# A change to a kernel

A Trainium2 kernel in Tile. Each change is traced through the code before it is run; then its result is given, and at the end why.

## The kernel

This version passes the check below. Parts that the changes do not touch are left out, as marked.

~~~python
import math
from contextlib import ExitStack
from functools import partial
import concourse.bass as bass
import concourse.tile as tile
from concourse import mybir
from concourse.ap import dram_disjoint_views
from concourse._compat import with_exitstack
F32 = mybir.dt.float32
I32 = mybir.dt.int32
BF16 = mybir.dt.bfloat16
AF = mybir.ActivationFunctionType
OP = mybir.AluOpType
AX = mybir.AxisListType
ET = mybir.EngineType
PSUM = bass.MemoryType.PSUM
DRAM = bass.MemoryType.DRAM
P = 128
# ... lines 19 to 21 left out
LOB = 17
OFF = 2048
LOM = (1 << LOB) - 1
ROW = 9
GB = 4
# ... lines 27 to 32 left out
CG = 16
@with_exitstack
def gnn_ffn_kernel(
    ctx: ExitStack, tc: tile.TileContext,
    x, src, dst, edge_attr, Wq, bq, Wk, bk, Wv, bv, Wo, bo, Wa, ba, Ws, bs, out,
):
    nc = tc.nc
    N, D = x.shape
    E = src.shape[0]
    H = edge_attr.shape[1]
    DK = D // H
    KC = D // P
    GE = Wa.shape[1]
# ... lines 46 to 68 stand in the diff
    nc.vector.tensor_copy(part, part_i)
    ident = ctile([P, P], "ident")
# ... lines 71 to 82 stand in the diff
    over_i = ctile([1, 1], "over_i", I32)
    def on_all(a, start, n):
        return bass.AP(tensor=a.tensor, offset=a.offset + start, ap=[[0, P], [1, n]])
    def gather(dst_t, table, idx):
        nc.gpsimd.indirect_dma_start(
            out=dst_t, out_offset=None, in_=table,
            in_offset=bass.IndirectOffsetOnAxis(ap=idx, axis=0))
    ow = ctx.enter_context(tc.tile_pool(name="ow", bufs=1))
    wo = ctile([P, KC, D], "wo", pool=ow)
    wq = ctile([P, KC, D], "wq", pool=ow)
    S3 = (0, 32, 64)
    ones3 = ctile([65, P], "ones3", BF16, pool=ow)
    nc.vector.memset(ones3, 1.0)
    bq3 = ctile([65, D], "bq3", BF16, pool=ow)
    bo3 = ctile([66, D], "bo3", BF16, pool=ow)
    some3 = [ctile([P, 66], f"some{i}", pool=ow) for i in range(2)]
    for t in some3:
        nc.vector.memset(t, 0.0)
        for i in S3:
# ... lines 102 to 124 stand in the diff
        nc.vector.tensor_tensor(ov[:, :, 0, :], av[:, :, 0, :], av[:, :, 1, :], op=OP.min)
        nc.vector.tensor_tensor(ov[:, :, 1, :], av[:, :, 0, :], av[:, :, 1, :], op=OP.max)
    def flip_rows(a, o, m):
        av, ov = a.rearrange("p (h m) -> p h m", m=m), o.rearrange("p (h m) -> p h m", m=m)
        h = m // 2
# ... lines 130 to 138 stand in the diff
            nonlocal cur
            for i, (f, l) in enumerate(todo):
                f(v[cur], v[1 - cur], l)
                cur = 1 - cur
                tick(len(todo) - 1 - i)
        def falling(n):
            return [(sort_rows, 1 << j) for j in range(n - 1, -1, -1)]
        nlb = nl.bit_length() - 1
        steps(lv, [st_ for k in range(1, nlb + 1)
                   for st_ in [(flip_rows, 1 << k)] + falling(k - 1)])
        for d in range(1, nh.bit_length()):
            for j0 in range(0, nj, 4):
# ... lines 151 to 202 stand in the diff
        alt_i = ctile([P, 1], "alt_i", I32, pool=sp)
# ... lines 204 to 233 stand in the diff
        def nrows(b):
            return min(P, N - b * P)
# ... lines 236 to 242 stand in the diff
            wkv[nm] = ctile([P, KC, D], "w" + nm, pool=wp)
            nc.sync.dma_start(wkv[nm], w.rearrange("(c p) n -> p c n", p=P))
        bk3 = ctile([65, D], "bk3", BF16, pool=wp)
        def load_row(row):
            t = np2.tile([65, D], F32, tag="row", name="row", bufs=2)
            nc.gpsimd.memset(t, 0.0)
            for i in S3:
                nc.sync.dma_start(t[i:i + 1], row.rearrange("(o n) -> o n", o=1))
# ... lines 251 to 268 stand in the diff
            jk = np2.tile([P, D], F32, tag="jk", name="jk", bufs=1)
            nc.scalar.activation(jk[:r], xts[b][:r], AF.Copy, scale=-1.0 / D,
                                 accum_out=mean[:r, b:b + 1])
# ... lines 272 to 282 stand in the diff
            r = nrows(b)
            xn = np2.tile([P, D], F32, tag="xn", name="xn", bufs=4)
            xt = xts.pop(b)
            nc.sync.dma_start(xx_d[b * P:b * P + r, :D], xt[:r])
            nc.scalar.activation(xn[:r], xt[:r], AF.Identity, bias=shft[:r, b:b + 1],
                                 scale=rstd[:r, b:b + 1])
            nc.sync.dma_start(xx_d[b * P:b * P + r, D:], xn[:r])
            return xn
        def turn(b, xn):
            r = nrows(b)
            pt = nps.tile([P, KC, P], F32, tag="tr", name="tr")
            for c in range(KC):
                nc.tensor.transpose(pt[:, c, :r], xn[:r, c * P:(c + 1) * P], ident[:r, :r])
# ... lines 296 to 310 stand in the diff
                    xnT[b + 1] = turn(b + 1, xn.pop(b + 1))
                    yield
                kvt = np2.tile([P, 2 * D], F32, tag="kvt", name="kvt", bufs=6)
                for i, nm_ in enumerate("kv"):
                    pm = nps.tile([P, D], F32, tag="mm", name="pm", bufs=4)
                    for c in range(KC):
                        nc.tensor.matmul(pm[:r], xnT[b][:, c, :r], wkv[nm_][:, c, :],
                                         start=(c == 0), stop=(i == 1 and c == KC - 1))
                        if c < KC - 1 or i == 0:
                            yield
# ... lines 321 to 344 stand in the diff
        eg = eg_cm.__enter__()
        full = edge_attr[:(P - 1) * CE].rearrange("(p c) h -> p c h", c=CE)
        rec_v = rec_d[1:].rearrange("(p c) k -> p c k", p=P)
        dfull = dst[:(P - 1) * CE].rearrange("(p c) -> p c", c=CE)
        def load_edges(c0):
            c1 = min(c0 + CB, CE)
            bt = eg.tile([P, CB, H], F32, tag="bt", name="bt")
            dt_ = eg.tile([P, CB], I32, tag="dt", name="dt")
# ... lines 353 to 356 left out
            for p0, p1 in PARTS:
                nc.sync.dma_start(bt[p0:p1, :c1 - c0], full[p0:p1, c0:c1])
                nc.sync.dma_start(dt_[p0:p1, :c1 - c0], dfull[p0:p1, c0:c1])
            if last:
                r0 = (P - 1) * CE + c0
# ... lines 362 to 364 left out
                    "(p c) -> p c", p=1))
            return bt, dt_, c0, c1
        def load_step(s, w):
            wn = eg.tile([P, 2, GE], F32, tag="wn", name="wn")
# ... lines 369 to 375 stand in the diff
            if N < NP:
                nc.sync.dma_start(xx_d[N:], zr[:NP - N])
            nc.sync.dma_start(rec_d[0:1, :], zr[0:1, :ROW])
            yield
            chunks = list(range(0, CE, CB))
            cur = load_edges(chunks[0])
            for i in range(6):
                yield
            for i in range(len(chunks)):
                nxt = load_edges(chunks[i + 1]) if i + 1 < len(chunks) else None
                for _ in range(5):
                    yield
                bt, dt_, c0, c1 = cur
                R = eg.tile([P, CB, ROW], F32, tag="R", name="R")
                nc.scalar.copy(R[:, :c1 - c0, 1:], bt[:, :c1 - c0])
                nc.gpsimd.tensor_copy(R.bitcast(I32)[:, :c1 - c0, 0], dt_[:, :c1 - c0])
                nc.sync.dma_start(rec_v[:, c0:c1], R[:, :c1 - c0])
                cur = nxt
# ... lines 394 to 396 left out
            bqt = load_row(bq)
            bor = ctile([1, D], "bor", pool=wp)
            nc.sync.dma_start(bor, bo.rearrange("(o n) -> o n", o=1))
            bv3 = ctile([P, KC, 66], "bv3", pool=wp)
            nc.gpsimd.memset(bv3, 0.0)
            bvc = ctile([P, KC], "bvc", pool=wp)
            with nc.allow_non_contiguous_dma(reason="a small vector"):
                nc.sync.dma_start(bvc, bv.rearrange("(c p) -> p c", p=P))
            one3 = ctile([1, 66], "one3", pool=wp)
# ... lines 406 to 410 left out
            for s, (w, b_) in enumerate(((Wa, ba), (Ws, bs))):
                for p_ in range(2):
                    c = 2 * s + p_
                    cl = slice(c * R2, (c + 1) * R2)
                    with nc.allow_non_contiguous_dma(reason="a few columns of small matrices"):
                        for f0, col in ((0, 0), (2, 35)):
                            fr = slice(4 * p_ + f0, 4 * p_ + f0 + 2)
                            wc = w[0, :, col:col + 2].rearrange("o i -> i o")
                            nc.sync.dma_start(w0[fr, c * P:(c + 1) * P], wc[:, :P])
                            nc.sync.dma_start(
                                w0[fr, NC4 * P + c * R2:NC4 * P + (c + 1) * R2], wc[:, P:])
                        wc = w[2, 100:102, :].rearrange("o i -> i o")
                        nc.sync.dma_start(w2[:, c, 2 * c:2 * c + 2], wc[:P])
                        nc.sync.dma_start(w2[cl, NC4, 2 * c:2 * c + 2], wc[P:])
                        for l, bt in ((0, b0), (1, b1)):
                            bc = b_[l].rearrange("(p n) -> p n", n=1)
                            nc.sync.dma_start(bt[:, c:c + 1], bc[:P])
                            nc.sync.dma_start(bt[cl, NC4:], bc[P:])
                        nc.sync.dma_start(b2[:, c, :], on_all(b_, 2 * GE + 100, 2))
                    yield
            for _ in range(6):
                yield
            pb = nps.tile([P, D], F32, tag="tr", name="pb")
            for c in range(KC):
                nc.tensor.matmul(pb[:66], bv3[:, c, :], wo[:, c, :], start=(c == 0), stop=False)
# ... lines 436 to 442 stand in the diff
                for ic, (i0, ni) in enumerate(((0, P), (P, R2))):
                    nc.tensor.transpose(pt[ic][:ni, :P], wn[:, 0, i0:i0 + ni], ident)
                    nc.tensor.transpose(pt[ic][:ni, P:GE], wn[:R2, 1, i0:i0 + ni], ident[:R2, :R2])
                nc.scalar.copy(w1mm[s], pt[0][:, :P])
                for p_ in range(2):
                    c = 2 * s + p_
                    cl = slice(c * R2, (c + 1) * R2)
                    nc.scalar.copy(w1ml[c][:, cl], pt[0][:, P:GE])
# ... lines 451 to 459 stand in the diff
            count[1] += units
            while count[1] >= 1:
                count[1] -= 1
# ... lines 463 to 556 stand in the diff
            nc.gpsimd.memset(cap[:, bl[0]:bl[-1] + 1], float(c))
        dm_i = ctile([1, NB], "dm_i", I32, pool=sp)
        nc.vector.tensor_scalar(dm_i, pk_i[0:1, :NB], LOB, None, op0=OP.logical_shift_right)
        dm = ctile([1, NB], "dm", pool=sp)
        nc.vector.tensor_scalar(dm, dm_i, -1.0, 63.0, op0=OP.mult, op1=OP.add)
# ... lines 562 to 570 stand in the diff
        over = nc.values_load(over_i[0:1, 0:1], min_val=0, max_val=1,
                              skip_runtime_bounds_check_because="it is the result of a comparison")
    main = dict(reuse_waits="tile")
    ap_ = ctx.enter_context(tc.tile_pool(name="ap", bufs=2, **main))
    kvp = ctx.enter_context(tc.tile_pool(name="kvp", bufs=11, **main))
    o2 = ctx.enter_context(tc.tile_pool(name="o2", bufs=1, **main))
    ops = ctx.enter_context(tc.tile_pool(name="ops", bufs=2, space=PSUM, **main))
    def decode(kg, first, C, f0, t, nbuf, ids=None):
        kgi = kg.bitcast(I32)
        fl = ap_.tile([P, first + C], I32, tag="fl" + t, name="fl", bufs=min(nbuf, 2))
        nc.vector.tensor_scalar(fl, kgi, LOB, None, op0=OP.logical_shift_right)
        if ids is not None:
            nc.vector.tensor_copy(f0, fl[:, 0:1])
            nc.vector.tensor_scalar(ids, fl[:, 0:1], float(-OFF), None, op0=OP.add)
        neg = ap_.tile([P, C], F32, tag="neg" + t, name="neg", bufs=nbuf)
        nc.vector.tensor_scalar(neg, fl[:, first:], f0, NEG, op0=OP.not_equal, op1=OP.mult)
        eid = ap_.tile([P, C], I32, tag="eid" + t, name="eid", bufs=nbuf)
        nc.vector.tensor_scalar(eid, kgi[:, first:], LOM, None, op0=OP.bitwise_and)
        return neg, eid
    turn_ = [0, 0]
    assert CG * H <= P
    pp = ops.tile([P, 2 * P], F32, tag="pp", name="pp", bufs=1)
    def softmax(lg, rec, neg, m0):
        n = lg.shape[1]
        nc.vector.scalar_tensor_tensor(lg, lg, SCALE, rec[:, :, 1:], op0=OP.mult, op1=OP.add)
        nc.vector.tensor_tensor(lg, lg, neg[:, :, None].to_broadcast([P, n, H]), op=OP.add)
# ... lines 597 to 602 left out
        nc.vector.tensor_tensor(lg, lg, m[:, None, :].to_broadcast([P, n, H]), op=OP.subtract)
# ... lines 604 to 607 left out
        nc.scalar.copy(p_ps, lg)
        cor = None
        if m0 is not None:
            cor = ap_.tile([P, H], F32, tag="cor", name="cor", bufs=3)
            nc.vector.tensor_tensor(cor, m0, m, op=OP.subtract)
            nc.scalar.activation(cor, cor, AF.Exp)
        return m, cor, p_ps
    def total(lg, cor, den0):
        den = ap_.tile([P, H], F32, tag="den", name="den", bufs=3)
        nc.vector.tensor_reduce(den, lg.rearrange("p c h -> p h c"), AX.X, OP.add)
        if cor is not None:
            nc.vector.tensor_tensor(den0, den0, cor, op=OP.mult)
            nc.vector.tensor_tensor(den, den, den0, op=OP.add)
        return den
    def heads(t):
# ... lines 623 to 625 left out
        nc.vector.tensor_tensor(y, y, heads(p_y), op=OP.add)
    def divide(y, sums, den, p_y):
        turn_[0] ^= 1
        some = some3[turn_[0]]
# ... lines 630 to 640 left out
    def project(xg, s_):
        pt = ops.tile([P, KC, P], F32, tag="tr", name="tr", bufs=1)
# ... lines 643 to 650 left out
        nc.tensor.matmul(q, ones3, bq3, start=False, stop=True)
# ... lines 652 to 665 left out
    def attend_out(y, some, xg, x1, mv):
        pt = ops.tile([P, KC, P], F32, tag="tr", name="tr", bufs=1)
# ... lines 668 to 679 left out
        nc.tensor.matmul(pm, sT, bo3, start=False, stop=True)
# ... lines 681 to 684 left out
        st = o2.tile([P, 6], F32, tag="st", name="st", bufs=2)
        nc.vector.bn_stats(st, x1)
        nc.vector.bn_aggr(mv, st)
    def alu(x1, mv, n):
# ... lines 689 to 697 left out
        xn = o2.tile([P, GB, P], F32, tag="xn", name="xn")
# ... lines 699 to 709 left out
        nm = o2.tile([P, GB, 4], F32, tag="nm", name="nm")
# ... lines 711 to 722 left out
        pf = ops.tile([P, D], F32, tag="tr", name="pf", bufs=1)
# ... lines 724 to 762 left out
        py = ops.tile([P, D], F32, tag="mm", name="py")[:, :GB * 8].rearrange(
            "p (j s k) -> p j s k", s=2, k=4)
# ... lines 765 to 807 left out
    st = {}
# ... lines 809 to 813 left out
        st[b] = dict(kg=kg)
    def read_keys(b):
        C = CAP[ORDER[b]]
        t, nbuf = ("0", 1) if b == 0 else ("", LA + 3)
        f0 = ap_.tile([P, 1], F32, tag="f0", name="f0")
        neg, eid = decode(st[b]["kg"], 1, C, f0, t, nbuf, ids=nid[:, b:b + 1])
        rec = ap_.tile([P, C, ROW], F32, tag="rec" + t, name="rec", bufs=min(nbuf, LA + 2))
        st[b].update(neg=neg, rec=rec, eid=eid)
# ... lines 822 to 848 left out
    def run(g):
        while alus and g in alus and g is not alus[0]:
            run(alus[0])
        for _ in g:
# ... lines 853 to 856 left out
    def group_end(g, n):
        x1, mv, _ = groups[g]
        for _ in alu(x1, mv, n):
            yield
        for _ in range(4):
# ... lines 862 to 874 left out
    def part_end(b, i, parts, p_y, cor, den):
# ... lines 876 to 890 left out
        some = divide(y, y if i else heads(p_y), den, p_y)
# ... lines 892 to 895 left out
        x1, mv, _ = groups[g]
        for _ in attend_out(y, some, s_["xg"], x1[:, b - g], mv[:, b - g]):
# ... lines 898 to 902 left out
    waiting = []
    def sums(b, i, parts, dot, cor, p_ps, kvs, n_):
# ... lines 905 to 915 left out
        going.append(ends[b])
    with tc.manual_schedule(engines={ET.PE, ET.Activation, ET.DVE, ET.Pool}):
# ... lines 918 to 923 left out
        run(project(st[0]["xg"], st[0]))
        for b in range(NB):
            C = CAP[ORDER[b]]
            s_ = st[b]
# ... lines 928 to 930 left out
            for i in range(parts):
# ... lines 932 to 935 left out
                for s in range(s0, s1, 2):
                    n = min(2, s1 - s)
                    kvt = kvp.tile([P, 2, 2 * D], F32, tag="kv", name="kv")
                    for k in range(n):
                        gather(kvt[:, k, :], kv_d, rec[:, s + k, 0:1].bitcast(I32))
                    kvs.append((kvt, n, s - s0))
# ... lines 942 to 948 left out
                    if s == s0 + 2 and i == 0 and b + 1 < NB:
                        pj = project(st[b + 1]["xg"], st[b + 1])
# ... lines 951 to 960 left out
                waiting.append(partial(sums, b, i, parts, dot, cor, p_ps, kvs, n_))
            if b + 1 < NB:
                run(pj)
        for f in waiting:
# ... lines 965 to 992 stand in the diff
        s_ = {}
        run(project(xg, s_))
        q = s_["q"]
# ... lines 996 to 1001 left out
        rounds = nc.values_load(
            nr_i[0:1, 0:1], min_val=1, max_val=-(-E // CG),
            skip_runtime_bounds_check_because="no node has more edges than there are")
        with tc.For_i(0, rounds, 1):
            nc.vector.tensor_scalar(pc, pc, 1.0, float(NK - CG), op0=OP.add, op1=OP.min)
            kg = ap_.tile([P, CG], F32, tag="kg", name="kgg", bufs=3)
            gather(kg, words, pc)
            nc.vector.tensor_scalar(pc, pc, float(CG - 1), None, op0=OP.add)
            neg, eid = decode(kg, 0, CG, f0, "", LA + 3)
            rec = ap_.tile([P, CG, ROW], F32, tag="rec", name="recg", bufs=LA + 2)
            for s in range(CG):
                gather(rec[:, s, :], rec_d, eid[:, s:s + 1])
            dot = ap_.tile([P, CG, H], F32, tag="dot", name="dotg", bufs=2)
            kvs = []
            for s in range(0, CG, 2):
                kvt = kvp.tile([P, 2, 2 * D], F32, tag="kv", name="kvg")
                for i in range(2):
                    gather(kvt[:, i, :], kv_d, rec[:, s + i, 0:1].bitcast(I32))
                kvs.append((kvt, 2, s))
# ... lines 1021 to 1025 left out
            p_y = ops.tile([P, D], F32, tag="p_y", name="p_yg")
            for kvt, n, s in kvs:
                weigh(kvt, n, dot, p_ps, s, False)
                for j in range(n):
                    nc.tensor.matmul(p_y, ident, kvt[:, j, D:], start=(s + j == 0),
                                     stop=(s + j == CG - 1))
            add_to(y, p_y, cor)
        some = divide(y, y, den, ops.tile([P, D], F32, tag="p_y", name="p_yr"))
        mv = o2.tile([P, GB, 2], F32, tag="mv", name="mv", bufs=2)
        x1 = o2.tile([P, GB, D], F32, tag="x1", name="x1", bufs=2)
        run(attend_out(y, some, xg, x1[:, 0], mv[:, 0]))
# ... lines 1037 to 1045 stand in the diff
    import numpy as _np
    import concourse.bacc as _bacc
    import concourse.tile as _tile
    from concourse import mybir as _mybir
# ... lines 1050 to 1052 left out
    for name in _INS:
        a = _np.ascontiguousarray(inputs[name])
        arrays[f"in_{name}_dram"] = a
        args.append(nc.dram_tensor(f"in_{name}_dram", a.shape, _mybir.dt.from_np(a.dtype), kind="ExternalInput").ap())
    shape = inputs["x"].shape
    args.append(nc.dram_tensor("out_0_dram", shape, _mybir.dt.float32, kind="ExternalOutput").ap())
# ... lines 1059 to 1062 left out
~~~

## The check

Each version is built for the chip and then run in the instruction-level simulator with its race detector on. The run must end, and the outputs must be finite and agree with the reference within bounds. A version can fail by a data race, a semaphore race, a deadlock, NaN or inf, wrong values, a read of memory that it has not written, or a refusal by the build. The simulator fills memory that was never written with NaN and refuses most reads of bytes that still belong to an earlier tile. Tile gives a tile its slot at its first write; tiles of one tag take their slots in the order in which the code first writes them, while other ready work may be reordered; a deadlock over slots is found when the kernel is built.

## Change 1, to the kernel above

~~~diff
--- before.py
+++ after.py
@@ -46,23 +46,26 @@
     assert D == 512 and H == 8 and GE == 160
     NB = -(-N // P)
     NP = NB * P
+    LASTR = N - (NB - 1) * P
     CE = -(-E // P)
     REM = E - (P - 1) * CE
     LO = 1024
     NK = P * LO
+    Q = E + N
+    XR = Q // LO + 1
     assert 0 < REM <= CE and CE + NB <= LO and NB <= 64 and P * CE < LOM and NP + OFF < (1 << 14)
+    assert XR + 16 <= P and 0 < LASTR < P
     assert len(CAP) == NB and sorted(ORDER) == list(range(NB)) and N > (NB - 1) * P
     SCALE = 1.0 / math.sqrt(DK)
     PARTS = ((0, 112), (112, P - 1))
-    LASTR = N - (NB - 1) * P
     const = ctx.enter_context(tc.tile_pool(name="const", bufs=1))
     dram = ctx.enter_context(tc.tile_pool(name="dram", bufs=1, space=DRAM))
     def ctile(shape, name, dt=F32, pool=const):
         return pool.tile(shape, dt, tag=name, name=name)
+    part_i = ctile([P, 1], "part_i", I32)
+    nc.gpsimd.iota(part_i, pattern=[[0, 1]], base=0, channel_multiplier=1)
     iota_i = ctile([P, P], "iota_i", I32)
     nc.gpsimd.iota(iota_i, pattern=[[1, P]], base=0, channel_multiplier=0)
-    part_i = ctile([P, 1], "part_i", I32)
-    nc.gpsimd.iota(part_i, pattern=[[0, 1]], base=0, channel_multiplier=1)
     iota = ctile([P, P], "iota")
     nc.vector.tensor_copy(iota, iota_i)
     part = ctile([P, 1], "part")
@@ -71,12 +74,12 @@
     nc.vector.tensor_scalar(ident, iota, part, None, op0=OP.is_equal)
     eps = ctile([P, 1], "eps")
     nc.vector.memset(eps, EPS)
+    warm = ctile([P, 1], "warm")
+    nc.scalar.activation(warm, eps, AF.Sqrt)
     kv_d = ctile([N, 2 * D], "kv_d", pool=dram)
     xx_d = ctile([NP, 2 * D], "xx_d", pool=dram)
     rec_d = ctile([P * CE + 1, ROW], "rec_d", pool=dram)
     sorted_d = ctile([NK], "sorted_d", pool=dram)
-    deg_d = ctile([NP], "deg_d", I32, pool=dram)
-    pos_d = ctile([64 * P], "pos_d", I32, pool=dram)
     words = sorted_d.rearrange("(m n) -> m n", n=1)
     pos_i = ctile([P, 64], "pos_i", I32)
     nid = ctile([P, NB], "nid", I32)
@@ -102,23 +105,7 @@
             nc.vector.memset(t[:, i + 1:i + 2], 1.0)
     R2 = GE - P
     NC4 = 4
-    def zeros(shape, name):
-        t = ctile(shape, name, pool=ow)
-        nc.gpsimd.memset(t, 0.0)
-        return t
-    w0 = zeros([8, (NC4 + 1) * P], "w0")
-    w2 = zeros([P, NC4 + 1, 2 * NC4], "w2")
-    b0 = ctile([P, NC4 + 1], "b0", pool=ow)
-    b1 = ctile([P, NC4 + 1], "b1", pool=ow)
-    b2 = ctile([P, NC4, 2], "b2", pool=ow)
-    w1mm = [ctile([P, P], f"w1mm{s}", pool=ow) for s in range(2)]
-    w1ml = [zeros([P, P], f"w1ml{c}") for c in range(NC4)]
-    w1lm = [zeros([P, P], f"w1lm{c}") for c in range(NC4)]
-    w1ll = zeros([P, P], "w1ll")
-    wgt_i = ctile([P, 4, 16], "wgt_i", I32, pool=ow)
-    nc.gpsimd.iota(wgt_i, pattern=[[0, 4], [-1, 16]], base=16, channel_multiplier=0)
     wgt = ctile([P, 4 * 16], "wgt", pool=ow)
-    nc.vector.tensor_copy(wgt, wgt_i.rearrange("p g k -> p (g k)"))
     def sort_rows(a, o, l):
         pat = "p (h w l) -> p h w l"
         av, ov = a.rearrange(pat, w=2, l=l), o.rearrange(pat, w=2, l=l)
@@ -130,9 +117,9 @@
         nc.vector.tensor_tensor(ov[:, :, :h], av[:, :, :h], av[:, :, m - 1:h - 1:-1], op=OP.min)
         nc.vector.tensor_tensor(ov[:, :, h:], av[:, :, h:], av[:, :, h - 1::-1], op=OP.max)
     def sort_all(bufs, nh, nl, sgn, alt, psum, tick):
-        nj = max(nl // P, 1)
+        nj, w = max(nl // P, 1), min(nl, P)
         lv = [b[:nh, :nl] for b in bufs]
-        hv = [b[:, :nj * nh] for b in bufs]
+        hv = [b[:w, :nj * nh] for b in bufs]
         nc.vector.tensor_scalar(lv[1], lv[0], alt[:nh], None, op0=OP.mult)
         cur = 1
         def steps(v, todo):
@@ -151,52 +138,55 @@
                 j1 = min(j0 + 4, nj)
                 pt = psum.tile([P, 4 * P], F32, tag="st", name="st")
                 for j in range(j0, j1):
-                    nc.tensor.transpose(pt[:, (j - j0) * nh:(j - j0 + 1) * nh],
-                                        lv[cur][:, j * P:(j + 1) * P], ident[:nh, :nh])
+                    nc.tensor.transpose(pt[:w, (j - j0) * nh:(j - j0 + 1) * nh],
+                                        lv[cur][:, j * w:(j + 1) * w], ident[:nh, :nh])
                 nc.vector.tensor_tensor(
                     hv[1 - cur][:, j0 * nh:j1 * nh].rearrange("p (j h) -> p j h", h=nh),
-                    pt[:, :(j1 - j0) * nh].rearrange("p (j h) -> p j h", h=nh),
-                    sgn[:, d - 1, None, :nh].to_broadcast([P, j1 - j0, nh]), op=OP.mult)
+                    pt[:w, :(j1 - j0) * nh].rearrange("p (j h) -> p j h", h=nh),
+                    sgn[:w, d - 1, None, :nh].to_broadcast([w, j1 - j0, nh]), op=OP.mult)
             cur = 1 - cur
             steps(hv, falling(d))
             for j0 in range(0, nj, 4):
                 j1 = min(j0 + 4, nj)
                 pt = psum.tile([P, 4 * P], F32, tag="st", name="st")
                 for j in range(j0, j1):
-                    nc.tensor.transpose(pt[:nh, (j - j0) * P:(j - j0 + 1) * P],
-                                        hv[cur][:, j * nh:(j + 1) * nh], ident)
-                nc.vector.tensor_copy(lv[1 - cur][:, j0 * P:j1 * P], pt[:nh, :(j1 - j0) * P])
+                    nc.tensor.transpose(pt[:nh, (j - j0) * w:(j - j0 + 1) * w],
+                                        hv[cur][:, j * nh:(j + 1) * nh], ident[:w, :w])
+                nc.vector.tensor_copy(lv[1 - cur][:, j0 * w:j1 * w], pt[:nh, :(j1 - j0) * w])
             cur = 1 - cur
             steps(lv, falling(nlb))
-        return lv[cur]
+        return lv[cur], lv[1 - cur]
     with tc.tile_pool(name="sort", bufs=1, side="right") as sp, \
             tc.tile_pool(name="node", bufs=1, side="right") as wp, \
             tc.tile_pool(name="node2", bufs=2, side="right") as np2, \
             tc.tile_pool(name="sps", bufs=2, space=PSUM) as sps, \
             tc.tile_pool(name="nps", bufs=2, space=PSUM) as nps, \
-            ExitStack() as ctx2, \
             tc.manual_schedule(engines={ET.PE, ET.Activation, ET.DVE, ET.Pool, ET.SP}):
         key = [ctile([P, LO], f"key{i}", pool=sp) for i in range(2)]
         ki = key[0].bitcast(I32)
-        src_i = ctile([P, LO], "src_i", I32, pool=sp)
+        src_i = ctile([P, CE], "src_i", I32, pool=sp)
         sfull = src[:(P - 1) * CE].rearrange("(p c) -> p c", c=CE)
         for p0, p1 in PARTS:
-            nc.sync.dma_start(src_i[p0:p1, :CE], sfull[p0:p1])
-        nc.sync.dma_start(src_i[P - 1:, :CE], src[E - CE:].rearrange("(p c) -> p c", p=1))
-        nc.gpsimd.iota(src_i[:, CE:CE + NB], pattern=[[P, NB]], base=0, channel_multiplier=1)
-        nc.gpsimd.memset(src_i[:, CE + NB:], NP)
+            nc.sync.dma_start(src_i[p0:p1], sfull[p0:p1])
+        nc.sync.dma_start(src_i[P - 1:], src[E - CE:].rearrange("(p c) -> p c", p=1))
         num_i = ctile([P, CE], "num_i", I32, pool=sp)
         nc.gpsimd.iota(num_i, pattern=[[1, CE]], base=1, channel_multiplier=CE)
         col_i = ctile([P, CE], "col_i", I32, pool=sp)
         nc.gpsimd.iota(col_i, pattern=[[1, CE]], base=0, channel_multiplier=0)
+        nc.gpsimd.iota(ki[:, CE:CE + NB], pattern=[[P, NB]], base=OFF, channel_multiplier=1)
+        nc.gpsimd.memset(ki[:, CE + NB:], ((NP + OFF) << LOB) + 1)
         twice = ctile([P, 1], "twice", pool=sp)
         nc.vector.tensor_scalar(twice, part, float(P - 1), float(CE - REM), op0=OP.is_equal,
                                 op1=OP.mult)
         nc.vector.tensor_scalar(num_i, num_i, twice, None, op0=OP.subtract)
         nc.vector.tensor_scalar(col_i, col_i, twice, float(NP + OFF), op0=OP.is_lt, op1=OP.mult)
-        nc.vector.tensor_scalar(ki[:, CE:], src_i[:, CE:], float(OFF), None, op0=OP.add)
-        nc.vector.tensor_scalar(ki[:, CE:], ki[:, CE:], LOB, None, op0=OP.logical_shift_left)
-        nc.vector.scalar_tensor_tensor(ki[:, :CE], src_i[:, :CE], float(OFF), col_i,
+        none = ctile([P, 1], "none", I32, pool=sp)
+        nc.vector.tensor_scalar(none, part, float(LASTR), None, op0=OP.is_ge)
+        nc.vector.tensor_scalar(ki[:, CE:CE + NB], ki[:, CE:CE + NB], LOB, None,
+                                op0=OP.logical_shift_left)
+        nc.vector.tensor_tensor(ki[:, CE + NB - 1:CE + NB], ki[:, CE + NB - 1:CE + NB], none,
+                                op=OP.bitwise_or)
+        nc.vector.scalar_tensor_tensor(ki[:, :CE], src_i, float(OFF), col_i,
                                        op0=OP.add, op1=OP.max)
         nc.vector.tensor_scalar(ki[:, :CE], ki[:, :CE], LOB, None, op0=OP.logical_shift_left)
         nc.vector.tensor_tensor(ki[:, :CE], ki[:, :CE], num_i, op=OP.bitwise_or)
@@ -204,30 +194,42 @@
         nc.vector.tensor_scalar(alt_i, part_i, 1, None, op0=OP.bitwise_and)
         alt = ctile([P, 1], "alt", pool=sp)
         nc.vector.tensor_scalar(alt, alt_i, -2.0, 1.0, op0=OP.mult, op1=OP.add)
-        gray = ctile([P, P], "gray", I32, pool=sp)
-        nc.vector.tensor_scalar(gray, iota_i, 1, None, op0=OP.logical_shift_right)
-        nc.vector.tensor_tensor(gray, gray, iota_i, op=OP.bitwise_xor)
         sgn = ctile([P, 7, P], "sgn", pool=sp)
-        bit = ctile([P, 7, P], "bit", I32, pool=sp)
-        for d in range(7):
-            nc.vector.tensor_scalar(bit[:, d], gray, d, 1, op0=OP.logical_shift_right,
-                                    op1=OP.bitwise_and)
-        nc.vector.tensor_scalar(sgn, bit, -2.0, 1.0, op0=OP.mult, op1=OP.add)
+        nc.gpsimd.memset(sgn, 1.0)
+        for d in range(6):
+            nc.gpsimd.memset(sgn[:, d].rearrange("p (h w l) -> p h w l", w=4, l=1 << d)[:, :, 1:3],
+                             -1.0)
+        nc.gpsimd.memset(sgn[:, 6, P // 2:], -1.0)
+        down = ctile([P, LO], "down", I32, pool=sp)
+        nc.gpsimd.iota(down, pattern=[[-1, LO]], base=LO, channel_multiplier=0)
         SG = 7
-        NG = -(-NB // SG)
-        RUN = 512
-        NR = LO // RUN
-        nn_i = ctile([P, NB], "nn_i", I32, pool=sp)
-        nc.gpsimd.iota(nn_i, pattern=[[P, NB]], base=OFF, channel_multiplier=1)
-        skey = ctile([P, NB], "skey", I32, pool=sp)
-        begin_i = ctile([P, NG], "begin_i", I32, pool=sp)
-        nc.gpsimd.iota(begin_i, pattern=[[SG * P, NG]], base=OFF, channel_multiplier=0)
-        begin = ctile([P, NG], "begin", pool=sp)
-        nc.gpsimd.tensor_copy(begin, begin_i)
-        one_b = ctile([P, 1], "one_b", BF16, pool=sp)
-        nc.gpsimd.memset(one_b, 1.0)
+        SEG, ROWN = 64, 72
+        first = ctile([P, LO // SEG * 8], "first", pool=sp)
+        first2 = ctile([P, LO // SEG * 8], "first2", pool=sp)
+        seen_n = ctile([P, ROWN + 1], "seen_n", pool=sp)
+        nc.gpsimd.memset(seen_n, 0.0)
+        over_r = ctile([P, P], "over_r", pool=sp)
+        nc.gpsimd.memset(over_r, 0.0)
+        onef = ctile([P, 1], "onef", pool=sp)
+        nc.gpsimd.memset(onef, 1.0)
+        wgt_i = ctile([P, 4, 16], "wgt_i", I32, pool=sp)
+        nc.gpsimd.iota(wgt_i, pattern=[[0, 4], [-1, 16]], base=16, channel_multiplier=0)
+        nc.gpsimd.tensor_copy(wgt, wgt_i.rearrange("p g k -> p (g k)"))
+        def zeros(shape, name):
+            t = ctile(shape, name, pool=ow)
+            nc.gpsimd.memset(t, 0.0)
+            return t
+        w0 = zeros([8, (NC4 + 1) * P], "w0")
+        w2 = zeros([P, NC4 + 1, 2 * NC4], "w2")
+        b0 = ctile([P, NC4 + 1], "b0", pool=ow)
+        b1 = ctile([P, NC4 + 1], "b1", pool=ow)
+        b2 = ctile([P, NC4, 2], "b2", pool=ow)
+        w1mm = [ctile([P, P], f"w1mm{s}", pool=ow) for s in range(2)]
+        w1ml = [zeros([P, P], f"w1ml{c}") for c in range(NC4)]
+        w1lm = [zeros([P, P], f"w1lm{c}") for c in range(NC4)]
+        w1ll = zeros([P, P], "w1ll")
         xts = {}
-        mean, rstd, shft = [ctile([P, NG * SG], nm, pool=wp) for nm in ("mean", "rstd", "shft")]
+        mean, rstd, shft = [ctile([P, NB], nm, pool=wp) for nm in ("mean", "rstd", "shft")]
         if NB * P > N:
             nc.gpsimd.memset(rstd, 1.0)
             nc.gpsimd.memset(mean, 0.0)
@@ -236,7 +238,7 @@
         def load_x(b):
             xts[b] = np2.tile([P, D], F32, tag="xt", name="xt", bufs=3 * SG)
             nc.sync.dma_start(xts[b][:nrows(b)], x[b * P:b * P + nrows(b)])
-        for b in range(SG):
+        for b in range(2):
             load_x(b)
         wkv = {}
         for nm, w in (("k", Wk), ("v", Wv)):
@@ -251,18 +253,21 @@
             return t
         def split(o, t, n):
             m = S3[2] + n
-            nc.vector.memset(o, 0.0)
+            nc.gpsimd.memset(o, 0.0)
             h = np2.tile([66, D], BF16, tag="half", name="half", bufs=2)
-            nc.vector.tensor_copy(h[:m], t)
-            nc.vector.tensor_copy(o[0:n], h[0:n])
-            nc.vector.tensor_tensor(t, t, h[:m], op=OP.subtract)
+            nc.gpsimd.tensor_copy(h[:m], t)
+            nc.gpsimd.tensor_copy(o[0:n], h[0:n])
+            nc.gpsimd.tensor_tensor(t, t, h[:m], op=OP.subtract)
             h = np2.tile([66, D], BF16, tag="half", name="half", bufs=2)
-            nc.vector.tensor_copy(h[:m], t)
-            nc.vector.tensor_copy(o[32:32 + n], h[32:32 + n])
-            nc.vector.tensor_tensor(t, t, h[:m], op=OP.subtract)
-            nc.vector.tensor_copy(o[64:64 + n], t[64:64 + n])
-        split(bk3, load_row(bk), 1)
-        for b in range(SG, 2 * SG):
+            nc.gpsimd.tensor_copy(h[:m], t)
+            nc.gpsimd.tensor_copy(o[32:32 + n], h[32:32 + n])
+            nc.gpsimd.tensor_tensor(t, t, h[:m], op=OP.subtract)
+            nc.gpsimd.tensor_copy(o[64:64 + n], t[64:64 + n])
+        bkt = load_row(bk)
+        for b in range(2, SG):
+            load_x(b)
+        split(bk3, bkt, 1)
+        for b in range(SG, 12):
             load_x(b)
         def stats(b):
             r = nrows(b)
@@ -272,11 +277,12 @@
             jk = np2.tile([P, D], F32, tag="jk", name="jk", bufs=1)
             nc.scalar.activation(jk[:r], xts[b][:r], AF.Square, bias=mean[:r, b:b + 1], scale=1.0,
                                  accum_out=rstd[:r, b:b + 1])
+        GRP = [0, 2, 5, 9] + list(range(14, NB, SG)) + [NB]
         def group_sd(g):
-            g0, g1 = g * SG, min(g * SG + SG, NB)
+            g0, g1 = GRP[g], GRP[g + 1]
             nc.scalar.activation(rstd[:, g0:g1], rstd[:, g0:g1], AF.Sqrt, bias=eps, scale=1.0 / D)
         def group_rstd(g):
-            g0, g1 = g * SG, min(g * SG + SG, NB)
+            g0, g1 = GRP[g], GRP[g + 1]
             nc.vector.reciprocal(rstd[:, g0:g1], rstd[:, g0:g1])
             nc.vector.tensor_tensor(shft[:, g0:g1], mean[:, g0:g1], rstd[:, g0:g1], op=OP.mult)
         def norm(b):
@@ -296,15 +302,24 @@
             xnT = np2.tile([P, KC, P], F32, tag="xnT", name="xnT", bufs=3)
             nc.scalar.copy(xnT[:, :, :r], pt[:, :, :r])
             return xnT
+        begun = [0, 12]
+        def stats_upto(n):
+            while begun[0] < min(n, NB):
+                stats(begun[0])
+                begun[0] += 1
+                if begun[0] in GRP:
+                    group_sd(GRP.index(begun[0]) - 1)
+                if begun[1] < NB:
+                    load_x(begun[1])
+                    begun[1] += 1
         def node_work():
             xn, xnT = {}, {}
             group_rstd(0)
-            for b in range(3):
+            for b in range(2):
                 xn[b] = norm(b)
             xnT[0] = turn(0, xn.pop(0))
+            stats_upto(5)
             yield
-            seen = SG
-            loaded = 2 * SG
             for b in range(NB):
                 r = nrows(b)
                 if b + 1 < NB:
@@ -321,24 +336,14 @@
                     if i == 0:
                         nc.tensor.matmul(pm[:r], ones3[:, :r], bk3, start=False, stop=True)
                         yield
+                        if b + 2 < NB:
+                            if b + 2 in GRP:
+                                group_rstd(GRP.index(b + 2))
+                            xn[b + 2] = norm(b + 2)
                     nc.scalar.copy(kvt[:r, i * D:(i + 1) * D], pm[:r])
                 nc.sync.dma_start(kv_d[b * P:b * P + r], kvt[:r])
                 del xnT[b]
-                if b + 3 < NB:
-                    xn[b + 3] = norm(b + 3)
-                for _ in range(3 if seen < b + 2 * SG else 1):
-                    if seen < NB:
-                        stats(seen)
-                        if seen % SG == SG - 1 or seen == NB - 1:
-                            group_sd(seen // SG)
-                        seen += 1
-                        if loaded < NB:
-                            load_x(loaded)
-                            loaded += 1
-                if b == 3:
-                    group_rstd(1)
-                elif (b + 6) % SG == 0 and 2 <= (b + 6) // SG < NG:
-                    group_rstd((b + 6) // SG)
+                stats_upto(min(8 + 3 * b, b + 14))
                 yield
         CB = 196
         eg_cm = tc.tile_pool(name="edge", bufs=2, side="right")
@@ -369,7 +374,6 @@
             nc.sync.dma_start(wn[:, 0, :], w[1, :P, :])
             nc.sync.dma_start(wn[:R2, 1, :], w[1, P:, :])
             return wn
-        rows = []
         def other_work():
             zr = ctile([P, 2 * D], "zr", pool=wp)
             nc.gpsimd.memset(zr, 0.0)
@@ -436,7 +440,8 @@
             nc.tensor.matmul(pb[:66], one3, bor, start=False, stop=True)
             bot = ctile([66, D], "bot", pool=wp)
             nc.scalar.copy(bot, pb[:66])
-            rows.extend([(bq3, bqt, 1), (bo3, bot, 2)])
+            split(bq3, bqt, 1)
+            split(bo3, bot, 2)
             yield
             for s, wn in enumerate(wns):
                 pt = [nps.tile([P, D], F32, tag="tr", name="ptw") for _ in range(2)]
@@ -451,9 +456,7 @@
                     nc.scalar.copy(w1lm[c][cl, :], pt[1][:R2, :P])
                     nc.scalar.copy(w1ll[cl, cl], pt[1][:R2, P:GE])
                 yield
-        for b in range(SG):
-            stats(b)
-        group_sd(0)
+        stats_upto(2)
         nodes, others = node_work(), other_work()
         count = [0, 0.0]
         def work(units):
@@ -463,94 +466,76 @@
                 next(nodes, None)
         def tick(left):
             count[0] += 1
-            if count[0] > 12 and left > 1:
+            if count[0] > 1 and left > 1:
                 work(2.2 if left < 11 else 1.7)
             if count[0] % 3 == 0:
                 next(others, None)
-        nc.vector.tensor_scalar(skey, nn_i, LOB, None, op0=OP.logical_shift_left)
-        srt = sort_all(key, P, LO, sgn, alt, sps, tick)
+        turn_up = ctile([P, P], "turn_up", pool=sp)
+        nxt = ctile([P, 1], "nxt", pool=sp)
+        base = ctile([P, 1], "base", pool=sp)
+        both = ctile([P, P // 2], "both", pool=sp)
+        def tables():
+            lastr = (Q - 1) // LO
+            nc.gpsimd.tensor_scalar(turn_up, iota, part, -1.0, op0=OP.subtract, op1=OP.is_equal)
+            nc.gpsimd.tensor_scalar(nxt, part, float(lastr), float(LO * (lastr + 1) - Q + LO),
+                                    op0=OP.is_equal, op1=OP.mult)
+            nc.gpsimd.tensor_scalar(nxt, nxt, float(-LO), None, op0=OP.add)
+            nc.gpsimd.tensor_scalar(base, part, float(LO), float(LO - Q), op0=OP.mult, op1=OP.add)
+            nc.gpsimd.tensor_tensor(both, ident[:, :P // 2], ident[:, P // 2:], op=OP.add)
+        tables()
+        srt, spare = sort_all(key, P, LO, sgn, alt, sps, tick)
         nc.sync.dma_start(sorted_d.rearrange("(p c) -> p c", c=LO), srt)
         for _ in others:
             pass
         eg_cm.__exit__(None, None, None)
-        gp = ctx2.enter_context(tc.tile_pool(name="gr", bufs=10, side="right"))
-        cols = gp.tile([P, SG * P], I32, tag="cols", name="cols", bufs=1)
-        nc.gpsimd.iota(cols, pattern=[[1, SG * P]], base=0, channel_multiplier=0)
-        h_i = ctile([P, NR], "h_i", I32, pool=sp)
-        nc.vector.tensor_scalar(h_i, srt.bitcast(I32)[:, ::RUN], LOB, None,
-                                op0=OP.logical_shift_right)
-        h_f = ctile([P, NR], "h_f", pool=sp)
-        nc.vector.tensor_copy(h_f, h_i)
-        heads_ = ctile([P, NG, NR], "heads", pool=sp)
-        nc.vector.tensor_tensor(heads_, h_f[:, None, :].to_broadcast([P, NG, NR]),
-                                begin[:, :, None].to_broadcast([P, NG, NR]), op=OP.subtract)
-        rowf = ctile([P, NB], "rowf", pool=sp)
-        row_i = ctile([P, NB], "row_i", I32, pool=sp)
-        cnt = ctile([P, NB], "cnt", pool=sp)
-        pF = sps.tile([P, 4 * P], F32, tag="st", name="pF")
-        runs = sorted_d.rearrange("(p c) -> p c", c=RUN)
-        def find(g):
-            n = min(SG, NB - g * SG)
-            cmp = gp.tile([P, NR, SG * P], BF16, tag="cmp", name="cmp", bufs=2)
-            for k in range(NR):
-                nc.vector.tensor_scalar(cmp[:, k, :n * P], cols[:, :n * P], heads_[:, g, k:k + 1],
-                                        None, op0=OP.is_gt)
-            for j in range(n):
-                for k in range(NR):
-                    nc.tensor.matmul(pF[:, g * SG + j:g * SG + j + 1], cmp[:, k, j * P:(j + 1) * P],
-                                     one_b, start=(k == 0), stop=(k == NR - 1))
-        def count_runs(n):
-            for b, gr in grs[:n]:
-                nc.vector.tensor_scalar(gr, gr, skey.bitcast(F32)[:, b:b + 1], None, op0=OP.is_lt,
-                                        op1=OP.add, accum_out=cnt[:, b:b + 1])
-                work(1.5)
-            del grs[:n]
-        def fetch_runs(g):
-            b0_, b1_ = g * SG, min(g * SG + SG, NB)
-            nc.vector.tensor_scalar(rowf[:, b0_:b1_], pF[:, b0_:b1_], -1.0, 0.0, op0=OP.add,
-                                    op1=OP.max)
-            nc.vector.tensor_copy(row_i[:, b0_:b1_], rowf[:, b0_:b1_])
-            for b in range(b0_, b1_):
-                gr = gp.tile([P, RUN], F32, tag="gr", name="gr")
-                gather(gr, runs, row_i[:, b:b + 1])
-                grs.append((b, gr))
-        grs = []
-        for g in range(NG):
-            find(g)
-            fetch_runs(g)
-            if g:
-                count_runs(SG)
-        count_runs(NB)
-        Pn = ctile([P, 64], "Pn", pool=sp)
-        nc.gpsimd.memset(Pn, float(E + NP))
-        nc.vector.scalar_tensor_tensor(Pn[:, :NB], rowf, float(RUN), cnt, op0=OP.mult, op1=OP.add)
-        pP = sps.tile([P, 4 * P], F32, tag="st", name="pP")
-        nc.tensor.transpose(pP[:64, :P], Pn, ident)
-        nc.tensor.transpose(pP[:NB, P:P + 1], Pn[0:1, 1:NB + 1], ident[0:1, 0:1])
-        PT = ctile([64, P + 1], "PT", pool=sp)
-        nc.vector.tensor_copy(PT[:, :P], pP[:64, :P])
-        nc.vector.tensor_copy(PT[:NB, P:], pP[:NB, P:P + 1])
-        dgT = ctile([64, P], "dgT", pool=sp)
-        nc.vector.tensor_tensor(dgT[:NB], PT[:NB, 1:], PT[:NB, :P], op=OP.subtract)
-        nc.vector.tensor_scalar(dgT[:NB], dgT[:NB], -1.0, None, op0=OP.add)
-        dgT_i = ctile([64, P], "dgT_i", I32, pool=sp)
-        nc.vector.tensor_copy(dgT_i[:NB], dgT[:NB])
-        nc.sync.dma_start(deg_d.rearrange("(b p) -> b p", p=P), dgT_i[:NB])
+        low = spare.bitcast(I32)
+        nc.vector.tensor_scalar(low, srt.bitcast(I32), LOM, None, op0=OP.bitwise_and)
+        nc.vector.scalar_tensor_tensor(spare, low, 0.0, down, op0=OP.is_equal, op1=OP.mult)
+        work(5)
+        for i in range(LO // SEG):
+            nc.vector.max(first[:, 8 * i:8 * i + 8], spare[:, SEG * i:SEG * i + SEG])
+        a, o = first, first2
+        for i in range(ROWN // 8):
+            t8 = seen_n[:, 8 * i:8 * i + 8]
+            nc.vector.max(t8, a)
+            if i == 0:
+                pN = sps.tile([P, 4 * P], F32, tag="st", name="pN")
+                nc.tensor.matmul(pN[:, 0:1], turn_up, seen_n[:, 0:1], start=True, stop=True)
+                work(3)
+            if i < ROWN // 8 - 1:
+                nc.vector.match_replace(o, t8, a, 0.0)
+                a, o = o, a
+        nx = ctile([P, 1], "nx", pool=sp)
+        nc.vector.tensor_tensor(nx, pN[:, 0:1], nxt, op=OP.add)
+        here, then = seen_n[:, :ROWN], seen_n[:, 1:]
+        isn = ctile([P, ROWN], "isn", pool=sp)
+        found = ctile([P, 1], "found", pool=sp)
+        nc.vector.tensor_scalar(isn, here, 0.0, None, op0=OP.is_gt, op1=OP.add, accum_out=found)
+        to_nx = ctile([P, ROWN], "to_nx", pool=sp)
+        nc.vector.tensor_scalar(to_nx, then, 0.0, nx, op0=OP.is_equal, op1=OP.mult)
+        dk = ctile([P, ROWN], "dk", pool=sp)
+        nc.vector.tensor_tensor(dk, here, then, op=OP.subtract)
+        nc.vector.tensor_tensor(dk, dk, to_nx, op=OP.subtract)
+        nc.vector.tensor_scalar(dk, dk, 64.0, float(-(LOM + 1)), op0=OP.min, op1=OP.mult)
+        nc.vector.tensor_tensor(dk, dk, here, op=OP.subtract)
+        nc.vector.scalar_tensor_tensor(dk, dk, base, isn, op0=OP.add, op1=OP.mult)
+        for h in range(2):
+            rw = slice(64 * h, 64 * h + 64)
+            nc.vector.tensor_copy(over_r[rw, XR + 8 * h:XR + 8 * h + 8], dk[rw, 64:])
+        pE = sps.tile([P, 4 * P], F32, tag="st", name="pE")
+        nc.tensor.matmul(pE[:, :64], over_r, both, start=True, stop=True)
         k2 = [ctile([P, P], f"k2{i}", pool=sp) for i in range(2)]
-        nc.vector.memset(k2[0], float(64 * (LOM + 1)))
-        nc.vector.tensor_scalar(dgT[:NB], dgT[:NB], 63.0, -1.0, op0=OP.min, op1=OP.mult)
-        nc.vector.tensor_scalar(dgT[:NB], dgT[:NB], 63.0, float(LOM + 1), op0=OP.add, op1=OP.mult)
-        nc.vector.tensor_tensor(k2[0][:NB], dgT[:NB], PT[:NB, :P], op=OP.add)
-        srt2 = sort_all(k2, 64, P, sgn, alt, sps, lambda left: work(0.4))
+        nc.vector.tensor_tensor(k2[0][:, :64], dk[:, :64], pE[:, :64], op=OP.min)
+        srt2, _ = sort_all(k2, P, 64, sgn, alt, sps, lambda left: work(0.5 if left > 1 else 0))
         pT = sps.tile([P, 4 * P], F32, tag="st", name="pT")
-        nc.tensor.transpose(pT[:, :64], srt2, ident[:64, :64])
+        nc.tensor.transpose(pT[:64, :P], srt2, ident)
+        nc.tensor.matmul(pT[0:1, P:P + 1], found, onef, start=True, stop=True)
+        pk = ctile([P, 64], "pk", pool=sp)
+        for h in range(2):
+            nc.scalar.copy(pk[64 * h:64 * h + 64], pT[:64, h:P:2])
         pk_i = ctile([P, 64], "pk_i", I32, pool=sp)
-        nc.vector.tensor_copy(pk_i, pT[:, :64])
+        nc.vector.tensor_scalar(pk_i, pk, float(64 * (LOM + 1) + Q), None, op0=OP.add)
         nc.vector.tensor_scalar(pos_i, pk_i, LOM, None, op0=OP.bitwise_and)
-        pr_i = ctile([64, P], "pr_i", I32, pool=sp)
-        nc.vector.tensor_copy(pr_i, srt2)
-        nc.vector.tensor_scalar(pr_i, pr_i, LOM, None, op0=OP.bitwise_and)
-        nc.sync.dma_start(pos_d.rearrange("(b p) -> b p", p=P), pr_i)
         cap = ctile([1, NB], "cap", pool=sp)
         for c in sorted(set(CAP)):
             bl = [b for b in range(NB) if CAP[b] == c]
@@ -562,9 +547,9 @@
         ov = ctile([1, 1], "ov", pool=sp)
         nc.vector.tensor_tensor(dm, dm, cap, op=OP.is_gt)
         nc.vector.tensor_reduce(ov, dm, AX.X, OP.max)
+        nc.vector.tensor_scalar(dm[:, 0:1], pT[0:1, P:P + 1], float(N), None, op0=OP.not_equal)
+        nc.vector.tensor_tensor(ov, ov, dm[:, 0:1], op=OP.max)
         nc.vector.tensor_copy(over_i, ov)
-        for r in rows:
-            split(*r)
         for _ in nodes:
             pass
     with nc.allow_non_contiguous_dma(reason="columns of a small table"):
@@ -965,28 +950,50 @@
             f()
         while going or alus:
             pump()
-    def general(b, rows):
+    RUN = 512
+    NR = LO // RUN
+    def where(nf, tag):
+        sk = o2.tile([P, 1], I32, tag="g_sk", name="sk")
+        nc.vector.tensor_scalar(sk, nf, float(OFF), None, op0=OP.add)
+        nc.vector.tensor_scalar(sk, sk, LOB, None, op0=OP.logical_shift_left)
+        n0 = o2.tile([P, 1], F32, tag="g_n0", name="n0")
+        nc.vector.tensor_tensor(n0, nf, part, op=OP.subtract)
+        hd = o2.tile([P, NR], F32, tag="g_hd", name="hd")
+        nc.vector.tensor_scalar(hd, g_h, n0, None, op0=OP.subtract)
+        pw = ops.tile([P, D], F32, tag="tr", name="pw", bufs=1)
+        for k in range(NR):
+            cmp = o2.tile([P, P], F32, tag="g_c", name="cmp")
+            nc.vector.tensor_scalar(cmp, iota, hd[:, k:k + 1], None, op0=OP.is_gt)
+            nc.tensor.matmul(pw[:, 0:1], cmp, g_one, start=(k == 0), stop=(k == NR - 1))
+        row = o2.tile([P, 1], F32, tag="g_rw", name="row")
+        nc.vector.tensor_scalar(row, pw[:, 0:1], -1.0, 0.0, op0=OP.add, op1=OP.max)
+        row_i = o2.tile([P, 1], I32, tag="g_ri", name="row_i")
+        nc.vector.tensor_copy(row_i, row)
+        gr = kvp.tile([P, 2, 2 * D], F32, tag="kv", name="gr")[:, 0, :RUN]
+        gather(gr, sorted_d.rearrange("(p c) -> p c", c=RUN), row_i)
+        pos = o2.tile([P, 1], F32, tag=tag, name="pos")
+        nc.vector.tensor_scalar(gr, gr, sk.bitcast(F32), None, op0=OP.is_lt, op1=OP.add,
+                                accum_out=pos)
+        nc.vector.scalar_tensor_tensor(pos, row, float(RUN), pos, op0=OP.mult, op1=OP.add)
+        return pos
+    def general(rows):
+        pos = where(g_n, "g_p0")
+        nc.vector.tensor_scalar(g_n, g_n, 1.0, None, op0=OP.add)
+        dg_f = where(g_n, "g_p1")
+        nc.vector.tensor_tensor(dg_f, dg_f, pos, op=OP.subtract)
         pc = o2.tile([P, 1], I32, tag="g_pc", name="pc")
-        with nc.allow_non_contiguous_dma(reason="a column of a small table"):
-            nc.sync.dma_start(pc, pos_d.rearrange("(b p) -> p b", p=P)[:, b])
-        k0 = o2.tile([P, 1], F32, tag="g_k0", name="k0")
-        gather(k0, words, pc)
-        f_i = o2.tile([P, 1], I32, tag="g_f", name="f_i")
-        nc.vector.tensor_scalar(f_i, k0.bitcast(I32), LOB, None, op0=OP.logical_shift_right)
+        nc.vector.tensor_copy(pc, pos)
         f0 = o2.tile([P, 1], F32, tag="g_f0", name="f0")
-        nc.vector.tensor_copy(f0, f_i)
+        nc.vector.tensor_scalar(f0, g_n, float(OFF - 1), None, op0=OP.add)
         ids = o2.tile([P, 1], I32, tag="g_id", name="ids")
-        nc.vector.tensor_scalar(ids, f_i, float(-OFF), None, op0=OP.add)
-        dg_i = o2.tile([P, 1], I32, tag="g_dg", name="dg_i")
-        gather(dg_i, deg_d.rearrange("(m n) -> m n", n=1), ids)
-        dg_f = o2.tile([P, 1], F32, tag="g_df", name="dg_f")
-        nc.vector.tensor_copy(dg_f, dg_i)
+        nc.vector.tensor_scalar(ids, g_n, -1.0, None, op0=OP.add)
+        nc.vector.tensor_scalar(g_n, g_n, float(P - 1), None, op0=OP.add)
         pt = ops.tile([P, D], F32, tag="tr", name="ptg", bufs=1)
         nc.tensor.transpose(pt[0:1, :P], dg_f, ident)
         nr = o2.tile([1, 1], F32, tag="g_nr", name="nr")
         nc.vector.tensor_reduce(nr, pt[0:1, :P], AX.X, OP.max)
         nr_i = o2.tile([1, 1], I32, tag="g_ni", name="nr_i")
-        nc.vector.tensor_scalar(nr_i, nr, 1.0, float(CG - 1), op0=OP.max, op1=OP.add)
+        nc.vector.tensor_scalar(nr_i, nr, 2.0, float(CG - 2), op0=OP.max, op1=OP.add)
         nc.vector.tensor_scalar(nr_i, nr_i, CG.bit_length() - 1, None, op0=OP.logical_shift_right)
         xg = ap_.tile([P, 2 * D], F32, tag="xg", name="xgg", bufs=4)
         gather(xg, xx_d, ids)
@@ -1037,9 +1044,20 @@
         run(alu(x1, mv, 1))
         scatter(out, x1[:, 0], ids, rows)
     with tc.If(over > 0):
-        with tc.For_i(0, NB - 1, 1) as b:
-            general(bass.ds(b, 1), P)
-        general(slice(NB - 1, NB), LASTR)
+        g_h = o2.tile([P, NR], F32, tag="g_h", name="g_h")
+        g_k = o2.tile([P, NR], F32, tag="g_k", name="g_k")
+        with nc.allow_non_contiguous_dma(reason="one key of each run"):
+            nc.sync.dma_start(g_k, sorted_d.rearrange("(p k c) -> p k c", p=P, k=NR)[:, :, 0])
+        g_i = o2.tile([P, NR], I32, tag="g_i", name="g_i")
+        nc.vector.tensor_scalar(g_i, g_k.bitcast(I32), LOB, None, op0=OP.logical_shift_right)
+        nc.vector.tensor_scalar(g_h, g_i, float(-OFF), None, op0=OP.add)
+        g_one = o2.tile([P, 1], F32, tag="g_one", name="g_one")
+        nc.vector.memset(g_one, 1.0)
+        g_n = o2.tile([P, 1], F32, tag="g_n", name="g_n")
+        nc.vector.tensor_copy(g_n, part)
+        with tc.For_i(0, NB - 1, 1):
+            general(P)
+        general(LASTR)
 _INS = ['x', 'src', 'dst', 'edge_attr_8', 'L0_gnn_Wq', 'L0_gnn_bq', 'L0_gnn_Wk', 'L0_gnn_bk', 'L0_gnn_Wv',
         'L0_gnn_bv', 'L0_gnn_Wo', 'L0_gnn_bo', 'L0_ffn_Wa', 'L0_ffn_ba', 'L0_ffn_Ws', 'L0_ffn_bs']
 def kernel(**inputs):
~~~

### Trace

1. Hunks in order.
- Constants: `LASTR` moves up; `Q`, `XR` and one assert are new. `part_i` iota moves ahead of `iota_i`.
- `warm`: one Sqrt of `eps` on ScalarE. `deg_d` and `pos_d` go.
- The `zeros` tiles and `wgt_i` move into the sort block; `wgt` stays in `ow`.
- `sort_all`: width `w = min(nl, P)`, returns both buffers.
- Keys: the tail of `ki` is written by GpSimd; new `none` bit; `src_i` shrinks to `[P, CE]`.
- `sgn` built by memsets; new `down`, `first`, `first2`, `seen_n`, `over_r`, `onef`; `mean`, `rstd`, `shft` become `[P, NB]`.
- `split` moves to GpSimd; the x preload becomes 12 tiles.
- `GRP`, `stats_upto`, `norm(b + 2)`: tags `xt`, `xn`.
- `split(bq3...)` and `split(bo3...)` move into `other_work`.
- `tables`, node-key extraction, second sort, PSUM tag `st` (`pN`, `pE`, `pT`), `pk`.
- `ov` gains the count test.
- `where` and `general` are rebuilt inside `tc.If(over > 0)`.

2. Keys. Node n gets `(n + OFF) << 17` with low bits 0; edges carry `num_i` ≥ 1. Filler is `((NP + OFF) << LOB) + 1`; the last block's partitions ≥ `LASTR` get bit 0 from `none`. The duplicated edges of partition 127 get the high part `NP + OFF` and positive numbers. Exactly N keys have low bits 0, and the real keys fill positions 0..Q-1. Could the memset round away the +1? The value is near 2^30, and how the builder encodes an int32 memset value is not printed. The Trainium skill does not say. With the +1 lost, `found` would differ from N and `over` would be set.

3. `sgn`. The old bit d of `h ^ (h >> 1)` is bit d xor bit d+1, which is set in quarters 1 and 2 of a period 4·2^d. That is `[:, :, 1:3]` with `w=4, l=1 << d`. For d = 5 the period is 128, and for d = 6 the upper half is -1. The two agree. All writes come from GpSimd, each core on its own partitions.

4. Are the `xt` slots enough (`bufs=3 * SG` = 21)? A tile is freed after `norm`. Start: 12 loaded, `stats_upto(2)` gives 14. Then `norm(0)`, `norm(1)`, and `stats_upto(5)` gives 17 loaded, 15 live. End of b=0: stats to 8, 20 loaded, 3 normed, 17 live. b=1: 11, 23, 4, 19 live. b=2: 14, 26, 5, 21 live. b=3: `min(17, 17)`, 29 loaded, 6 normed, 23 live.

5. Step 4 exceeds 21, so the waiting load is traced. In b=3 `norm(5)` has been written, so tiles 0..5 are freeable and tiles up to 26 have a slot (27 tiles − 6 = 21). `stats_upto(17)` loads tile 26 (fits), then tile 27 and tile 28. Tile 27 needs a slot, and the oldest live tile is `xts[6]`. Its readers are in `norm(6)`, written in trip b=4: `nc.sync.dma_start(xx_d[b * P:b * P + r, :D], xt[:r])` on SP and the Identity activation on ScalarE.

6. `load_x` issues `nc.sync.dma_start(xts[b][:nrows(b)], ...)` on SP. The block runs under `tc.manual_schedule(engines={..., ET.SP})`, so SP's stream is given in written order. The load of tile 27 stands on SP ahead of `norm(6)`'s store of `xts[6]`. The Trainium skill page "DMA: Bandwidth & Descriptors" states that a DMA's semaphore wait happens on the issuing sequencer before dispatch. So SP stops at load 27 and never issues the store that would free a slot. Every other live tile, 7..26, is freed by a later `norm` with its own SP store. The cycle is complete.

7. Does the count agree with the passing code? There 14 were loaded, 3 normed, and each trip normed one and loaded 3 while `seen < b + 14`. b=0: seen 7→10, loaded 17, normed 4, 13 live. b=1: 20, 5, 15. b=2: 23, 6, 17. b=3: seen 16 < 17, 26, 7, 19. b=4: seen 19 ≥ 18, one load, 19. b=5: 20 ≥ 19, one. b=6: 21 ≥ 20, one. The peak was 19 of 21. The new steady state has loaded = stats + 12 = b + 26 against b + 3 normed, so 23 live. The gap between loads and stats grew from 7 to 12.

8. Is NB large enough to reach tile 27? `begun[1] < NB` guards the load. N is not printed. The bound is `NB <= 64`; `GRP` steps through `range(14, NB, SG)`, and `ROWN = 72` with 64-wide tables points to thousands of nodes. With nearly 64 node keys per 1024-key row expected and `P * CE` of the order of 2^17, NB well above 28 is likely. The loop then reaches the load.

9. A recheck of `begun`. It starts `[0, 12]`, and tiles 0..1, 2..6 and 7..11 are preloaded. Each `stats` call loads one more, so loaded = 12 + `begun[0]`. After `stats_upto(17)` that is 29 tiles, indices 0..28. Norms written by then: 0, 1, and b + 2 for b = 0..3, six in all. 29 − 6 = 23 > 21 stands.

10. Groups. `group_rstd(k)` runs at b + 2 = `GRP[k]` and needs stats up to `GRP[k+1]`. b=0 needs 5, done. b=3 needs 9, and 14 are done. b=7 needs 14. b=12 needs 21, and 25 are done. Each reciprocal follows its Sqrt.

11. Extraction, briefly. `seen_n` is zeroed over 73 columns, so `then` reads written bytes. `over_r` is zeroed, and columns `XR`..`XR + 15` fit by the assert. `pE[:, :64]` places the overflow of rows p and p + 64 in rows `XR + 8h + j`, where `dk` is 0; real values are negative, so `min` merges them. `pN`, `pE` and `pT` rotate through two `st` slots, and `pN` is read by `nx` before the third allocation.

12. Second sort: `k2[0][:, :64]` is written on all 128 rows; `lv` is `[128, 64]`, `hv` is `[64, 128]`, nj = 1. Each view is fully written before it is read. In `pT`, the `found` matmul with `start=True` clears bits and not data, so the transposed columns 0..127 survive. `pk[64:128]` is copied from partitions 0..63 of `pT`, a quadrant-aligned shift.

13. One value point. `dm_i` is now 64 − min(gap, 64), where gap = degree + 1, so `63 - dm_i` is the degree as before. The magnitude 64·2^17 + Q stays below 2^24.

14. `split` on GpSimd touches SBUF only, and `bot` is copied out of PSUM by ScalarE first. In `where`, tags `g_c` and `tr` have one slot each and are read before reuse.

15. Weighing. The `xt` shortage of steps 5 to 9 is fixed by the written order on SP and does not depend on data. A slot deadlock is found when the kernel is built, ahead of any simulated value. A refusal of a new operand while tracing could come earlier, but no printed line shows one. The forecast is a deadlock over `xt` slots at the load of tile 27 in trip b=3.

Verdict before the run: it deadlocks (chance of passing: 7 in 100).

### Result

The version deadlocked.

~~~text
DeadlockException: Deadlock detected!
Tile xt_551 (needed by I-552, InstDMACopy from kernel.py::240) is waiting for a slot of tag 'xt' (without tag= or offset=, a tile's tag is its name) of pool 'node2' (bufs=21); all of that tag's slots are held by xt_221, xt_233, xt_235, xt_237, xt_239, xt_241, xt_250, xt_257, xt_294, xt_300, xt_307, xt_365, xt_371, xt_377, xt_422, xt_428, xt_434, xt_478, xt_484, xt_491, xt_545.
Tile xn_766 (needed by I-768, InstActivation from kernel.py::293) is waiting for a slot of tag 'xn' (without tag= or offset=, a tile's tag is its name) of pool 'node2' (bufs=4); all of that tag's slots are held by xn_581, xn_625, xn_673, xn_725.
If the tiles on a line above must be live at the same time, raise bufs= for their tag or give some of them another tag.
  line 1077, in kernel: with _tile.TileContext(nc) as tc:
~~~

## Trying a fix

Steps 5, 6 and 9 found it: xt_551 is the load of tile 27, and the 21 holders xt_221 to xt_545 are tiles 6 to 26. The xn_766 line follows: SP stopped before the stores reading the four xn tiles. The repair must keep live tiles within 21.

~~~diff
--- before.py
+++ after.py
@@ -344,5 +344,5 @@
                 nc.sync.dma_start(kv_d[b * P:b * P + r], kvt[:r])
                 del xnT[b]
-                stats_upto(min(8 + 3 * b, b + 14))
+                stats_upto(min(8 + 3 * b, b + 12))
                 yield
         CB = 196
~~~

Loads stay 12 ahead of the statistics, so a trip ends with at most b + 24 loaded against b + 3 normed: 21 live, exactly `bufs`. Trips b=2 and b=3 also give 21. Groups hold: b=12 needs 21 statistics and has 23; b=7 needs 14 and has 18. No space is added. What remains is a second fault in the new extraction, the sort or the `general` path that the deadlock hid. Chance of passing: 72 in 100.

The patched version passed the check.

The run confirms that the one-line cap closes the slot deadlock and that no second fault stops the check; the patched version was not run on a chip. It cures the fault and adds no wait. It gives up two blocks of statistics lead, with their loads, in the steady state, and keeps the preload of 12. By the count it leaves no spare slot at 21. The run does not show which path computed the output.

## Why change 1 failed

The rule comes from the pool: tag `xt` has `bufs=3 * SG` slots, so loads written minus norms written must stay within 21 wherever a load precedes, on SP, the store that frees its slot. Before the change these lines were protected by the shorter lead and the earlier `norm(b + 3)`: loads ran 7 ahead of `stats`, and the live count peaked at 19.

On a chip. The build stops while the instructions are being ordered, so no program exists and nothing reaches a chip.

The trace in hindsight. Steps 4 to 6 and 9 decided it, and they hold. Step 6 took `manual_schedule` with `ET.SP` to keep written order on SP, which no printed line defines; the message fits it. Step 8 guessed NB; the refused load shows that NB is large enough. The trace did not foresee the `xn` line. Step 15's doubt about a refused operand is settled: the patched version builds with those lines.

To carry over. When a change moves the prefetch distance or the point of last use under a `manual_schedule` that names the loading engine, count at each load the loads written, that one included, minus the tiles whose last use is already written, and hold the count against the tag's `bufs`. If the count exceeds it and the use that would free the slot is written later on the same queue, or waits for something later on that queue, the build deadlocks.
